# A change to a kernel

A Trainium2 kernel in raw Bass. Each change is traced through the code before it is run; then its result is given, and at the end why.

## The inputs

From the reference program:

~~~python
kernel_name = 'mk_gnn_preln_d1_gnn_r8_af5081'
_drawn_inputs = setup_inputs
def setup_inputs(seed: int=0):
    np.random.seed(seed)
    _w = jnp.asarray
    def _rec_inputs():
        import jax
        import jax.numpy as jnp
        _gk = jax.random.key(seed)
        x = -0.000202 + 1 * jax.random.normal(jax.random.fold_in(_gk, 1), (12500, 128), jnp.float32)
        src = jax.random.randint(jax.random.fold_in(_gk, 2), (200000,), 0, 12500, jnp.int32)
        dst = jax.random.randint(jax.random.fold_in(_gk, 3), (200000,), 0, 12500, jnp.int32)
        _o = jnp.argsort(dst, stable=True)
        src = src[_o]
        dst = dst[_o]
        return (x, src, dst)
    x, src, dst = _rec_inputs()
    def _L0_gnn_setup():
        import jax, jax.numpy as jnp
        import numpy as np
        N, E, F, H, L = (6250, 75000, 128, 128, 5)
        key = jax.random.key(seed)
        ks = jax.random.split(key, 16)
        s = 1.0 / np.sqrt(H)
        u = lambda k, shape: jax.random.uniform(k, shape, jnp.float32, -s, s)
        return {'x': jax.random.normal(ks[0], (N, F), jnp.float32), 'edge_index': jax.random.randint(ks[1], (2, E), 0, N, jnp.int64), 'enc_w1': u(ks[2], (H, F)), 'enc_b1': u(ks[3], (H,)), 'enc_w2': u(ks[4], (H, H)), 'enc_b2': u(ks[5], (H,)), 'conv_w': u(ks[6], (L, H, H)), 'gru_wih': u(ks[7], (3 * H, H)), 'gru_whh': u(ks[8], (3 * H, H)), 'gru_bih': u(ks[9], (3 * H,)), 'gru_bhh': u(ks[10], (3 * H,)), 'dec_w1': u(ks[11], (H, H)), 'dec_b1': u(ks[12], (H,)), 'dec_w2': u(ks[13], (F, H)), 'dec_b2': u(ks[14], (F,))}
    _L0_gnn_all = _L0_gnn_setup()
    _L0_gnn_in = {k: v for k, v in _L0_gnn_all.items() if k in ('enc_w1', 'enc_b1', 'enc_w2', 'enc_b2', 'conv_w', 'gru_wih', 'gru_whh', 'gru_bih', 'gru_bhh', 'dec_w1', 'dec_b1', 'dec_w2', 'dec_b2')}
    del _L0_gnn_all
    return {'x': x, 'src': src, 'dst': dst, 'L0_gnn_enc_w1': _L0_gnn_in['enc_w1'], 'L0_gnn_enc_b1': _L0_gnn_in['enc_b1'], 'L0_gnn_enc_w2': _L0_gnn_in['enc_w2'], 'L0_gnn_enc_b2': _L0_gnn_in['enc_b2'], 'L0_gnn_conv_w': _L0_gnn_in['conv_w'], 'L0_gnn_gru_wih': _L0_gnn_in['gru_wih'], 'L0_gnn_gru_whh': _L0_gnn_in['gru_whh'], 'L0_gnn_gru_bih': _L0_gnn_in['gru_bih'], 'L0_gnn_gru_bhh': _L0_gnn_in['gru_bhh'], 'L0_gnn_dec_w1': _L0_gnn_in['dec_w1'], 'L0_gnn_dec_b1': _L0_gnn_in['dec_b1'], 'L0_gnn_dec_w2': _L0_gnn_in['dec_w2'], 'L0_gnn_dec_b2': _L0_gnn_in['dec_b2']}
def setup_inputs(seed=0):
    import zlib
    import numpy as np
    out = dict(_drawn_inputs(seed))
    spreads = {}
    factors = {'L0_gnn_enc_w1': 3.444,
     'L0_gnn_enc_b1': 5.835,
     'L0_gnn_enc_w2': 3.867,
     'L0_gnn_enc_b2': 9.198,
     'L0_gnn_conv_w': 4.2,
     'L0_gnn_gru_wih': 2.715,
     'L0_gnn_gru_whh': 21.298,
     'L0_gnn_gru_bih': 200.0,
     'L0_gnn_gru_bhh': 200.0,
     'L0_gnn_dec_b1': 8.0,
     'L0_gnn_dec_b2': 4.985}
    for name, (base, spread) in spreads.items():
        noise = np.random.default_rng([zlib.crc32(name.encode()), seed]).standard_normal(out[name].shape)
        drawn = base * np.exp(spread * noise) if base else spread * noise
        out[name] = jnp.asarray(drawn.astype(out[name].dtype))
    for name, factor in factors.items():
        out[name] = (out[name] * factor).astype(out[name].dtype)
    return out
~~~

## The kernel

This version passes the check below. Parts that the changes do not touch are left out, as marked.

~~~python
from contextlib import ExitStack
import concourse.bass as bass
from concourse import mybir
P = 128
F32 = mybir.dt.float32
F32R = mybir.dt.float32r
BF16 = mybir.dt.bfloat16
FP16 = mybir.dt.float16
U8 = mybir.dt.uint8
I16 = mybir.dt.int16
I32 = mybir.dt.int32
ALU = mybir.AluOpType
ACT = mybir.ActivationFunctionType
AX_X = mybir.AxisListType.X
N_NODES = 12500
N_EDGES = 200000
LAYERS = 5
# ... lines 18 to 20 left out
CHUNK = 512
J = CHUNK // P
CHUNKS = -(-N_NODES // CHUNK)
LAST = CHUNKS - 1
LAST_J = -(-(N_NODES - LAST * CHUNK) // P)
NODES_PAD = LAST * CHUNK + LAST_J * P
BLOCKS = NODES_PAD // P
TILES = -(-N_EDGES // P)
GT = 8
GROUPS = -(-TILES // GT)
GROUP_NODES = NODES_PAD // GROUPS
# ... lines 32 to 37 left out
STEPS = CHUNK // GROUP_NODES
ITER_TILES = STEPS * GT
TAIL_GROUPS = GROUPS - LAST * STEPS
# ... lines 41 to 43 left out
SUM_COLS = CHUNK + MARGIN
DENSE_CHUNKS = 13
PAIRS = LAST - DENSE_CHUNKS
EARLY = 12
FIRST_PAIRS = 6
FIRST_STRIPS = (7, 8, 9, 10, 11, 6)
PIECE = 7
PIECES = BLOCKS // PIECE
UNITS = ((0, 4), (4, 7))
FIRST_PORTIONS = ((0, 2, 3, 4, 5, 6, 1), (0, 1, 2, 4, 5, 3, 6))
AHEAD, FRONT = (0, 6), (8, 12)
# ... lines 55 to 62 left out
QUARTER = 128
# ... lines 64 to 66 left out
PAIR_NODES = 2 * SUB
# ... lines 68 to 70 left out
G_LAST = 7
TAIL_SETS = CHUNK_SETS // TAIL_GROUPS
LAYER_STEPS = GROUPS - DENSE_CHUNKS * STEPS
LAYER_PIECES = DENSE_CHUNKS * PIECES
# ... lines 75 to 83 left out
assert GROUP_NODES * GROUPS == NODES_PAD and GROUPS % SLOTS == 0 and STEPS == 2 * SLOTS and TAIL_GROUPS == SLOTS
# ... lines 85 to 87 left out
assert sorted(sum(STEP_PIECES, ())) == list(range(PIECES)) and LAST % (2 * X_PARTS) == 0
W_ENC1, W_ENC2, W_IH, W_HH, W_DEC1, W_DEC2, W_CONV = 0, 1, 2, 5, 8, 9, 10
W_BLOCKS = W_CONV + LAYERS
B_ENC1, B_ENC2, B_IH, B_HH, B_DEC1 = 0, 1, 2, 5, 8
B_COLS = 9
R, Z, N = 0, 1, 2
# ... lines 94 to 101 left out
def in_stages(*stages, between=None):
    for number in range(CHUNKS + len(stages) - 1):
        for s in reversed(range(len(stages))):
            chunk = number - s
            if stages[s] and 0 <= chunk <= LAST:
                stages[s](chunk, LAST_J if chunk == LAST else J)
# ... lines 108 to 110 left out
    if not isinstance(value, int) or value > 0:
        engine.wait_ge(semaphore, value)
class Stage:
    def __init__(self, number):
        self.number = number
        self.layer = max(0, number - 1)
        self.building, self.first_strips = number == 0, number == 1
        self.c0 = EARLY if self.building else 0 if self.first_strips else DENSE_CHUNKS
        first = (0, 0) if self.first_strips else (self.c0 - 1, STEPS - 1)
        end = (FIRST_PAIRS, 0) if self.first_strips else (LAST, TAIL_GROUPS - 1)
        self.n_strips = 0 if self.building else FIRST_PAIRS if self.first_strips else DENSE_CHUNKS
        self.groups = [divmod(g, STEPS) for g in range(first[0] * STEPS + first[1], end[0] * STEPS + end[1] + 1)]
        self.halves = 2 * (end[0] + 1) - (2 * first[0] + first[1] // SLOTS)
        self.staged = end[0] + 1 - first[0]
        self.moves = FIRST_PAIRS + 1 if self.first_strips else LAST - self.c0
        self.old_loads = ((EARLY + 1, 0) if self.building else (FIRST_PAIRS, FIRST_PAIRS) if self.first_strips
                          else (DENSE_CHUNKS + 1, PAIRS))
        earlier = [Stage(n) for n in range(number)]
        self.v = LAST - EARLY + 1 if self.first_strips else self.layer * CHUNKS
        self.group = sum(len(e.groups) for e in earlier) - (first[0] * STEPS + first[1])
        self.half = sum(e.halves for e in earlier) - (2 * first[0] + first[1] // SLOTS)
        self.iteration = sum(e.staged for e in earlier) - first[0]
        self.moved = sum(e.moves for e in earlier)
        self.move0 = self.moved + (1 if self.first_strips else -self.c0)
        self.strips = sum(e.n_strips for e in earlier)
        self.old = [sum(e.old_loads[i] for e in earlier) for i in range(2)]
        self.tiles_before = [sum(tiles_of(c, s) for e in earlier for c, s in e.groups if s % SLOTS == slot) for slot in range(SLOTS)]
        if number > 1:
            self.spread_gru()
    def pieces_to(self, step):
# ... lines 141 to 147 stand in the diff
    def strip_end(self, i):
        return next(t for t in range(-1, LAYER_STEPS) if self.pieces_to(t) >= (i + 1) * PIECES)
    def spread_gru(self):
        ready = [(self.strip_end(i) + 2, i) for i in range(DENSE_CHUNKS)]
        ready += [((d + 1) * STEPS + (2 if d < PAIRS - 1 else 1), DENSE_CHUNKS + d) for d in range(PAIRS)]
        self.gru_at, at = {}, -3
        for step, chunk in sorted(ready) + [(LAYER_STEPS, LAST)]:
            at = self.gru_at[chunk] = max(step, at + 3)
        self.order = sorted(self.gru_at, key=lambda chunk: self.gru_at[chunk])
        for i in range(DENSE_CHUNKS - 1):
# ... lines 158 to 164 stand in the diff
            return c * (2 * 16 * GT) + (self.gathered(at, s) - at * 2 * 16 * GT)
        slot = s % SLOTS
        return 16 * (self.tiles_before[slot] + sum(tiles_of(*g) for g in self.groups if g <= (c, s) and g[1] % SLOTS == slot))
    def strip_chunk(self, i):
        return FIRST_STRIPS[i] if self.first_strips else i
    def number_of(self, chunk):
        if self.layer == 0:
            if chunk >= EARLY:
                return chunk - EARLY
            return self.v + (2 * FIRST_STRIPS.index(chunk) if chunk in FIRST_STRIPS else 2 * chunk + 1)
        return self.order.index(chunk)
    def piece(self, i, p):
        if self.number > 1 and isinstance(i, int) and i == 0:
            return 2 * FIRST_PORTIONS[min(1, self.layer - 1)][p // 2] + p % 2
        return p
    def unit(self, i, p, u):
        return (i + self.strips) * STRIP_UNITS + (p * len(UNITS) + u)
    def pieces_loaded(self, i, p):
        return (i + self.strips) * (16 * PIECES // 2) + 16 * (p // 2 + 1)
    def old_loaded(self, d, kind):
        return d * 16 + 16 * (self.old[kind] + 1)
def gnn(nc, x, src, dst, dst_next, firsts, group_firsts, dst_rows, windows, weights, biases, dec_b2, out):
    table = [nc.dram_tensor(f"table{i}", (NODES_PAD, 2 * H), F32, kind="Internal").ap() for i in range(2)]
    states = nc.dram_tensor("states", (CHUNKS, P, CHUNK), F32, kind="Internal").ap()
    adjacency = nc.dram_tensor("adjacency", (4 * DENSE_CHUNKS, P, BLOCKS * QUARTER), U8, kind="Internal").ap()
    sums = nc.dram_tensor("sums", (NODES_PAD + DUMP_ROWS, H), F32, kind="Internal").ap()
    def chunk_rows(rows, c, j):
        if j == J:
            return rows[0:LAST * CHUNK, :].rearrange("(c j p) f -> c p j f", p=P, j=J)[c, :, :, :]
        return rows[LAST * CHUNK:NODES_PAD, :].rearrange("(j p) f -> p j f", p=P)
# ... lines 195 to 197 left out
    with ctx:
# ... lines 199 to 221 left out
        running = sb("running", [P, SUM_COLS])
        chunk_sum = sb("chunk_sum", [P, CHUNK])
        strip_sum = sb("strip_sum", [P, CHUNK])
        h_old = [sb("h_old0", [P, CHUNK]), sb("h_old1", [P, CHUNK])]
# ... lines 226 to 318 left out
        r_ps, z_ps = ps("r_ps"), ps("z_ps")
        four_ps = ctx.enter_context(nc.psum_tensor("four_ps", [P, 4 * CHUNK], F32))
        hn_ps, table_ps, dec_ps, strip_ps = (four_ps[:, i * CHUNK:(i + 1) * CHUNK] for i in range(4))
        four_banks = four_ps[:, :].rearrange("p (b e) -> p b e", b=4)
        tr_ps, enc1_ps, enc2_ps = r_ps, z_ps, hn_ps
# ... lines 324 to 361 left out
        agg_added = sem("agg_added")
        chunk_moved = sem("chunk_moved")
        h_loaded = [sem("h_loaded0"), sem("h_loaded1")]
        gates_ps = sem("gates_ps")
        gates_rz = sem("gates_rz")
        cand = sem("cand")
# ... lines 368 to 393 left out
        g_src = [sem(f"g_src{i}") for i in range(LAYERS)]
        g_gathered = [sem(f"g_gathered{i}") for i in range(LAYERS)]
        g_step = [sem(f"g_step{i}") for i in range(LAYERS)]
        g_product = [sem(f"g_product{i}") for i in range(LAYERS)]
        g_scattered = [sem(f"g_scattered{i}") for i in range(LAYERS)]
# ... lines 399 to 402 left out
        def wblock(k):
            return w[:, k * H:(k + 1) * H]
        def choose(engine, general, building, strips, layers):
# ... lines 406 to 408 left out
            with engine.Else():
                building(Stage(0))
                strips(Stage(1))
                for number in range(2, LAYERS + 1):
                    layers(Stage(number))
        @block.sync
        def _(sp):
            for to, of in ((dst_i, dst), (first_i, firsts), (group_firsts_i, group_firsts), (dst_next_all, dst_next)):
                sp.dma_start(to, of).then_inc(edges_loaded, 16)
# ... lines 418 to 440 left out
            for c in range(CHUNKS):
                j = LAST_J if c == LAST else J
# ... lines 443 to 451 left out
            def load_old(c, j, buffer, last_use):
# ... lines 453 to 455 left out
                sp.dma_start(h_old[buffer][:, 0:j * P], states[c, :, 0:j * P]).then_inc(h_loaded[buffer], 16)
            def new_state(layer, v, n, c, j):
                if layer < LAYERS - 1:
# ... lines 459 to 461 left out
            def new_table(layer, v, n, c, j):
                if layer < LAYERS - 1:
# ... lines 464 to 484 left out
            def building(k):
# ... lines 486 to 508 left out
                load_old(LAST, LAST_J, 0, v)
# ... lines 510 to 517 left out
            def next_portion(k, portion):
                if k.layer < LAYERS - 1:
# ... lines 520 to 522 left out
            def strips(k):
                c0, n_strips = k.c0, k.n_strips
                def step_pieces(i, s):
                    for p in STEP_PIECES[s]:
                        if p + 2 < PIECES:
                            load_piece(k, i, p + 2)
                        elif i < n_strips - 1:
# ... lines 530 to 532 left out
                def iteration(i):
                    v = i * 2 + (k.v - 2)
                    for s in range(STEPS):
# ... lines 536 to 548 left out
                        if s == 6 and i == 0:
                            new_state(0, k.v - 1, None, LAST, LAST_J)
                            load_old(k.strip_chunk(0), J, 0, k.v - 1)
                            new_table(0, k.v - 1, None, LAST, LAST_J)
# ... lines 553 to 571 left out
            def layers(k):
                layer, c0 = k.layer, k.c0
                last_layer = layer == LAYERS - 1
                following = None if last_layer else Stage(k.number + 1)
                def load_after(i, p):
# ... lines 577 to 579 left out
                    elif following:
                        load_piece(following, i - DENSE_CHUNKS, p)
                def states_and_tables(step):
                    for chunk, t in k.active(step):
                        v, n, j = k.v + k.order.index(chunk), k.order.index(chunk), LAST_J if chunk == LAST else J
                        if t == 4:
                            new_state(layer, v, n, chunk, j)
                            if chunk < DENSE_CHUNKS - 1:
                                load_old(chunk + 1, J, 0, v)
                            if chunk == DENSE_CHUNKS - 1:
                                load_old(LAST, LAST_J, 0, v)
                            if DENSE_CHUNKS <= chunk < LAST - 1:
                                load_old(chunk + 1, J, 1, v)
                        if t == (7 if last_layer else 5):
                            new_table(layer, v, n, chunk, j)
                load_old(0, J, 0, k.v - 1)
                for i, p in k.pieces_at(-1):
                    load_after(i, p)
                for step in range(LAYER_STEPS + G_LAST):
                    if step < LAYER_STEPS:
                        for i, p in k.pieces_at(step):
# ... lines 601 to 607 left out
                    if step == k.gru_at[DENSE_CHUNKS - 1] + 5:
                        next_portion(k, 3)
                next_portion(k, 6)
            def general():
                def one_chunk(layer, c, j):
# ... lines 613 to 616 left out
                    sp.dma_start(h_old[0][:, 0:j * P], states[c, :, 0:j * P]).then_inc(h_loaded[0], 16)
# ... lines 618 to 620 left out
                for layer in range(LAYERS):
# ... lines 622 to 628 left out
                    one_chunk(layer, LAST, LAST_J)
# ... lines 630 to 632 left out
        def _(pool):
# ... lines 634 to 642 left out
            const(nc.gpsimd.iota(h_old[0][:, 0:KEYS].bitcast(I32), pattern=[[1, KEYS]], base=1, channel_multiplier=0))
# ... lines 644 to 663 left out
            def gather_half(k, c, half, steps):
                pool.wait_ge(src_staged, c * 2 + (k.half + half + 1))
                pool.sem_inc(turns[0], 1)
                for s in steps:
                    slot = s % SLOTS
                    wait(pool, summed, c * STEPS + (k.group + s - SLOTS + 1))
# ... lines 670 to 695 left out
            def general():
# ... lines 697 to 708 left out
                for layer in range(LAYERS):
# ... lines 710 to 717 left out
        def _(act):
            for to, of in ((src_i, src), (w[:, :], weights), (b[:, :], biases), (b2_row, dec_b2)):
                act.dma_start(to, of).then_inc(loaded, 16)
# ... lines 721 to 750 left out
            def gates(v, j):
                n = j * P
                act.wait_ge(gates_ps, 4 * v + 1)
                wait(act, gru, 5 * v)
                nc.scalar.activation(gate_r[:, 0:n], r_ps[:, 0:n], ACT.Sigmoid, bias=b_rz[:, R:R + 1]).then_inc(gates_rz, 1)
                act.wait_ge(gates_ps, 4 * v + 2)
                nc.scalar.activation(gate_z[:, 0:n], z_ps[:, 0:n], ACT.Sigmoid, bias=b_rz[:, Z:Z + 1]).then_inc(gates_rz, 1)
            def candidate(v, j):
                n = j * P
                act.wait_ge(gru, 5 * v + 2)
                nc.scalar.activation(gate_n[:, 0:n], pre_n[:, 0:n], ACT.Tanh, bias=b[:, B_IH + N:B_IH + N + 1]).then_inc(cand, 1)
# ... lines 762 to 776 left out
            def count_edges(i, q):
# ... lines 778 to 785 left out
                to = quarter_counts[:, u, :].rearrange("p (k d) -> p k d", d=QUARTER)[:, :, at:at + PAIR_NODES]
                of = four_banks[:, q % 2 * 2:q % 2 * 2 + 2, 0:KEYS]
                nc.scalar.activation(to.rearrange("p k (b d) -> p b k d", d=SUB), of.rearrange("p b (k d) -> p b k d", d=SUB),
                                     ACT.Copy).then_inc(counts_out, 1)
            def building(k):
                def iteration(i):
                    has_gru = not (isinstance(i, int) and i == 0)
                    v = i + (k.v - 1)
                    for s in range(STEPS):
# ... lines 795 to 798 left out
                        if has_gru and s == 1:
                            gates(v, J)
                        if has_gru and s == 4:
                            make_table(v, J, r_ps)
# ... lines 803 to 807 left out
                for s in range(TAIL_GROUPS):
# ... lines 809 to 812 left out
                    if s == 1:
                        gates(v, J)
                make_table(v, J, r_ps)
            def expand(k, i, p):
                for u, (a, e) in enumerate(UNITS):
# ... lines 818 to 821 left out
                    to = counts[:, p % 2, a:e, :].rearrange("p k (q d) -> p k q d", d=QUARTER)
                    nc.scalar.activation(to, of, ACT.Copy).then_inc(expanded, 1)
# ... lines 824 to 826 left out
            def chunk_step(layer, t, v, n, j):
                last_layer = layer == LAYERS - 1
                if t == 1:
                    gates(v, j)
# ... lines 831 to 838 left out
            def strips(k):
                def middle(i, s, v):
                    if s == 0 and i > 0:
                        strip_done(k, i - 1)
                    if i == 0 and 2 <= s <= 5:
                        chunk_step(0, s - 1, k.v - 1, None, LAST_J)
# ... lines 845 to 851 left out
                    v = i * 2 + (k.v - 2)
                    for s in range(STEPS):
                        pieces = STEP_PIECES[s]
                        for p in pieces[:-1]:
                            expand(k, i, p)
                        if len(pieces) > 1:
                            middle(i, s, v)
                        expand(k, i, pieces[-1])
                        if len(pieces) == 1:
                            middle(i, s, v)
                strip_done(k, k.n_strips - 1)
                v = k.v + 2 * (k.n_strips - 1)
                chunk_step(0, 4, v - 1, None, J)
                chunk_step(0, 1, v, None, J)
                chunk_step(0, 2, v, None, J)
                chunk_step(0, 1, v + 1, None, J)
                chunk_step(0, 4, v, None, J)
                chunk_step(0, 2, v + 1, None, J)
                chunk_step(0, 4, v + 1, None, J)
            def layers(k):
                layer = k.layer
                following = None if layer == LAYERS - 1 else Stage(k.number + 1)
                def widen(i, p):
                    if i < DENSE_CHUNKS:
                        expand(k, i, p)
                    else:
                        expand(following, 0, p)
                    if p == 0 and i > 0:
                        strip_done(k, i - 1)
# ... lines 881 to 890 stand in the diff
                for step in range(LAYER_STEPS):
                    for i, p in k.pieces_at(step):
                        widen(i, p)
                    if not following and step == LAYER_STEPS - LIGHT:
                        strip_done(k, DENSE_CHUNKS - 1)
                    gru_steps(step)
                for step in range(LAYER_STEPS, LAYER_STEPS + G_LAST):
                    gru_steps(step)
            def general():
                def one_chunk(layer, c, j):
                    v = c + layer * CHUNKS
                    gates(v, j)
                    candidate(v, j)
                    if layer < LAYERS - 1:
                        make_table(v, j)
                    else:
                        relu_state(v, c, j)
                        relu_first(c, j)
                        sigmoid_out(c, j)
                for layer in range(LAYERS):
                    one_chunk(layer, 0, J)
                    with act.Fori(1, LAST) as c:
                        one_chunk(layer, c, J)
                    one_chunk(layer, LAST, LAST_J)
            choose(act, general, building, strips, layers)
        @block.vector
        def _(dve):
            n_prep = [0]
            def done(instruction):
# ... lines 920 to 937 left out
            done(ops.tensor_copy(key_cols, h_old[0][:, 0:KEYS].bitcast(I32)))
# ... lines 939 to 951 left out
            done(stats_of(LAST, LAST_J))
# ... lines 953 to 1043 left out
            def stage(k, c):
                wait(dve, selected, c * STEPS + k.group)
                ops.tensor_copy(dst_stage[:, :], dst_rel[:, bass.ds(c * ITER_TILES, ITER_TILES)]).then_inc(dst_staged, 1)
                dve.wait_ge(dst_staged, c + (k.iteration + 1))
            def select(k, c, s):
                wait(dve, placed, c * STEPS + (k.group + s - 1))
# ... lines 1050 to 1053 left out
            def select_next(k, c, s, end):
                if s + 1 < STEPS:
                    if not (isinstance(c, int) and c == LAST and s + 1 >= end):
# ... lines 1057 to 1064 left out
            def combine(k, c, s):
                g = c * STEPS + (k.group + s)
# ... lines 1067 to 1072 left out
            def add(k, c, s, sum_used=None):
                g = c * STEPS + (k.group + s)
                part = placed_ps[s % 2]
                dve.wait_ge(placed, g + 1)
                wait(dve, agg_added, 2 * g)
                at = s * GROUP_NODES
                if s == 0:
                    if sum_used is not None:
                        dve.wait_ge(gates_ps, 4 * sum_used + 4)
                    whole = CHUNK - MARGIN
                    ops.tensor_tensor(chunk_sum[:, whole:CHUNK], running[:, whole:CHUNK], part[:, 0:MARGIN], ALU.add).then_inc(chunk_moved, 1)
                    ops.tensor_copy(chunk_sum[:, 0:whole], running[:, 0:whole]).then_inc(chunk_moved, 1)
                    dve.wait_ge(chunk_moved, c * 2 + 2 * k.move0)
                    ops.tensor_tensor(running[:, 0:MARGIN], running[:, CHUNK:SUM_COLS], part[:, MARGIN:OLD], ALU.add).then_inc(agg_added, 1)
                else:
                    cols = running[:, at - MARGIN:at + MARGIN]
                    ops.tensor_tensor(cols, cols, part[:, 0:OLD], ALU.add).then_inc(agg_added, 1)
                ops.tensor_copy(running[:, at + MARGIN:at + MARGIN + GROUP_NODES], part[:, OLD:WINDOW]).then_inc(agg_added, 1)
# ... lines 1091 to 1095 left out
            def add_first_dense(k, c):
                g = (c - 1) * STEPS + (k.group + STEPS - 1)
                dve.wait_ge(placed, g + 1)
                wait(dve, agg_added, 2 * g)
                ops.tensor_copy(running[:, 0:MARGIN], placed_ps[(STEPS - 1) % 2][:, OLD:WINDOW]).then_inc(agg_added, 2)
            def add_second_dense(k, c):
                g = c * STEPS + k.group
                dve.wait_ge(placed, g + 1)
                wait(dve, agg_added, 2 * g)
                ops.tensor_tensor(running[:, 0:MARGIN], running[:, 0:MARGIN], placed_ps[0][:, MARGIN:OLD], ALU.add).then_inc(agg_added, 1)
                ops.tensor_copy(running[:, MARGIN:MARGIN + GROUP_NODES], placed_ps[0][:, OLD:WINDOW]).then_inc(agg_added, 1)
            def add_restart(k, sum_used):
                dve.wait_ge(placed, k.group + 1)
                dve.wait_ge(agg_added, 2 * k.group)
                dve.wait_ge(gates_ps, 4 * sum_used + 4)
                ops.tensor_copy(chunk_sum[:, 0:LAST_J * P], running[:, 0:LAST_J * P]).then_inc(chunk_moved, 2)
                dve.wait_ge(chunk_moved, 2 * k.move0)
                ops.tensor_copy(running[:, 0:OLD - MARGIN], placed_ps[0][:, MARGIN:OLD]).then_inc(agg_added, 1)
                ops.tensor_copy(running[:, MARGIN:MARGIN + GROUP_NODES], placed_ps[0][:, OLD:WINDOW]).then_inc(agg_added, 1)
            def before_candidate(v, j, hn=hn_ps, i_n=r_ps):
                n = j * P
                dve.wait_ge(gates_rz, 2 * v + 1)
                dve.wait_ge(gates_ps, 4 * v + 3)
                wait(dve, cand, v)
                ops.scalar_tensor_tensor(out=pre_n[:, 0:n], in0=hn[:, 0:n], scalar=b[:, B_HH + N:B_HH + N + 1],
                                         in1=gate_r[:, 0:n], op0=ALU.add, op1=ALU.mult).then_inc(gru, 1)
                dve.wait_ge(gru, 5 * v + 1)
                dve.wait_ge(gates_ps, 4 * v + 4)
                ops.tensor_tensor(pre_n[:, 0:n], pre_n[:, 0:n], i_n[:, 0:n], ALU.add).then_inc(gru, 1)
            def after_candidate(layer, v, n, j, h):
                to = j * P
                dve.wait_ge(cand, v + 1)
                if layer == LAYERS - 1:
                    wait(dve, dec2_done, n)
                ops.tensor_tensor(diff[:, 0:to], h[:, 0:to], gate_n[:, 0:to], ALU.subtract).then_inc(gru, 1)
                dve.wait_ge(gru, 5 * v + 3)
                dve.wait_ge(gates_rz, 2 * v + 2)
                ops.tensor_tensor(diff[:, 0:to], diff[:, 0:to], gate_z[:, 0:to], ALU.mult).then_inc(gru, 1)
                dve.wait_ge(gru, 5 * v + 4)
                if layer < LAYERS - 1:
                    dve.wait_ge(table_sum, v + CHUNKS)
                    dve.wait_ge(state_stored, 16 * (v + CHUNKS))
                else:
                    dve.wait_ge(state_stored, 16 * CHUNKS * LAYERS)
                    dve.wait_ge(table_sum, CHUNKS * LAYERS)
                    wait(dve, relu_ready, n)
                ops.tensor_tensor(h_new[:, 0:to], diff[:, 0:to], gate_n[:, 0:to], ALU.add).then_inc(gru, 1)
            def add_bias(n, j):
                dve.wait_ge(dec2_done, n + 1)
                dve.wait_ge(table_stored, 16 * CHUNKS * LAYERS)
# ... lines 1146 to 1159 left out
            def building(k):
                c0 = k.c0
                def iteration(i):
# ... lines 1163 to 1165 left out
                    for s in range(STEPS):
# ... lines 1167 to 1172 left out
                        elif first and s == 1:
# ... lines 1174 to 1178 left out
                        if not first and s == 2:
                            before_candidate(v, J, r_ps, z_ps)
                        if not first and s == 3:
                            after_candidate(0, v, None, J, h_old[0])
                        if not first and s == 5:
                            low_halves(v + CHUNKS, J, r_ps)
# ... lines 1185 to 1202 left out
                for s in range(TAIL_GROUPS):
# ... lines 1204 to 1208 left out
                    if s == 2:
                        before_candidate(v, J, r_ps, z_ps)
                    if s == 3:
                        add(k, LAST, s)
                        after_candidate(0, v, None, J, h_old[0])
                    for t in range(TAIL_SETS // 2, TAIL_SETS):
                        one_hots(EARLY, TAIL_SETS * s + t)
                low_halves(v + CHUNKS, J, r_ps)
            def chunk_step(layer, t, v, n, j, h):
                last_layer = layer == LAYERS - 1
# ... lines 1219 to 1228 left out
            def strips(k):
                def iteration(i):
                    v = i * 2 + (k.v - 2)
                    for s in range(STEPS):
# ... lines 1233 to 1235 left out
                        elif s > 0 or i > 0:
                            add_previous(k, i, s, sum_used=k.v - 1 if i < 2 else v - 1)
                        combine(k, i, s)
                        if i == 0 and 2 <= s <= 5:
                            chunk_step(0, s - 1, k.v - 1, None, LAST_J, h_old[0])
                        if i > 1 and s < 3:
                            chunk_step(0, s + 4, v - 1, None, J, h_old[1])
                        if i > 0 and s < 7:
                            chunk_step(0, s, v, None, J, h_old[0])
                        if i > 0 and s > 4:
                            chunk_step(0, s - 4, v + 1, None, J, h_old[1])
# ... lines 1247 to 1256 left out
                chunk_step(0, 4, v - 1, None, J, h_old[1])
                for t in (2, 3, 4):
                    chunk_step(0, t, v, None, J, h_old[0])
                for t in (2, 3, 4):
                    chunk_step(0, t, v + 1, None, J, h_old[1])
            def layers(k):
                layer, c0 = k.layer, k.c0
                def gru_steps(step):
                    for chunk, t in k.active(step):
                        h = h_old[0 if chunk < DENSE_CHUNKS or chunk == LAST else 1]
                        chunk_step(layer, t, k.v + k.order.index(chunk), k.order.index(chunk), LAST_J if chunk == LAST else J, h)
# ... lines 1268 to 1273 left out
                for step in range(LAYER_STEPS):
# ... lines 1275 to 1278 left out
                    elif step == 1:
                        add_second_dense(k, c)
                    else:
                        add_previous(k, c, s, sum_used=k.v + k.order.index(c - 2) if c > c0 + 1 else k.v - 1)
                    if step < LAYER_STEPS - 1:
                        combine(k, c, s)
                        gru_steps(step)
                    else:
                        gru_steps(step)
                        combine(k, c, s)
                        add(k, c, s)
                for step in range(LAYER_STEPS, LAYER_STEPS + G_LAST):
                    gru_steps(step)
            def general():
                def one_tile(layer, t):
# ... lines 1294 to 1296 left out
                    elif layer > 0:
# ... lines 1298 to 1318 left out
                def one_chunk(layer, c, j):
# ... lines 1320 to 1324 left out
                    after_candidate(layer, v, c, j, h_old[0])
                    if layer < LAYERS - 1:
# ... lines 1327 to 1330 left out
                for layer in range(LAYERS):
# ... lines 1332 to 1339 left out
                    one_chunk(layer, LAST, LAST_J)
            choose(dve, general, building, strips, layers)
        @block.tensor
        def _(pe):
            mm = nc.tensor.matmul
            pe.wait_ge(consts, N_CONSTS)
            for i in range(FIRST_COLS):
                pe.wait_ge(hot_limits, i + 1)
                for d in range(DENSE_CHUNKS):
                    last = mm(agg_ps[0][:, d:d + 1], before_limit[i % 2][:, d * P:(d + 1) * P], ones_bf[:, :],
# ... lines 1350 to 1352 left out
            mm(dec_ps[:, 0:H], ones_all[0:1, :], b2_row, start=True, stop=True).then_inc(b2_sum, 1)
            def rows_of(target, lhs, weight, j):
                for t in range(j):
                    last = mm(target[:, t * H:(t + 1) * H], lhs[:, t * P:(t + 1) * P], weight, start=True, stop=True)
# ... lines 1357 to 1363 left out
            def first_product(c, j):
# ... lines 1365 to 1367 left out
                mm(enc1_ps[:, 0:n], wblock(W_ENC1), xT[:, 0:n], start=True, stop=True).then_inc(enc1_done, 1)
            def second_product(c, j):
# ... lines 1370 to 1372 left out
                mm(enc2_ps[:, 0:n], wblock(W_ENC2), encT[:, 0:n], start=True, stop=True).then_inc(enc2_done, 1)
            def first_table(c, j):
                pe.wait_ge(h0_ready, c + 1)
                wait(pe, table_out, c)
                rows_of(table_ps, first_states[c % 2], wblock(W_CONV), j).then_inc(table_sum, 1)
            in_stages(transposes, first_product, second_product, first_table)
            pe.wait_ge(keys_made, 1)
            for i in range(N_FLAGS):
                last = mm(agg_ps[1][0:1, 0:1], flags[:, i:i + 1], ones_all[:, 0:1], start=(i == 0), stop=(i == N_FLAGS - 1))
# ... lines 1382 to 1390 left out
            def sum_group(k, c, s):
                g = c * STEPS + (k.group + s)
# ... lines 1393 to 1396 left out
                wait(pe, agg_added, 2 * (g - 1))
                for t in range(n_tiles):
                    last = mm(agg_ps[s % 2][:, 0:2 * H], selection[:, s % 2, t, :], messages[:, slot, t, :, :].rearrange("p i f -> p (i f)"),
                              start=(t == 0), stop=(t == n_tiles - 1), skip_group_check=True)
                last.then_inc(summed, 1)
            def place_group(k, c, s):
                pe.wait_ge(combined, c * STEPS + (k.group + s + 1))
                mm(placed_ps[s % 2], rows[:, :], place[:, :], start=True, stop=True, skip_group_check=True).then_inc(placed, 1)
            def gates(v, j, a, complete, h, h_ready):
                n = j * P
                pe.wait_ge(*h_ready)
                wait(pe, gates_rz, 2 * v)
                wait(pe, cand, v)
                for gate, bank in ((R, r_ps), (Z, z_ps)):
                    mm(bank[:, 0:n], wblock(W_HH + gate), h[:, 0:n], start=True, stop=False)
                pe.wait_ge(*complete)
                for gate, bank in ((R, r_ps), (Z, z_ps)):
                    mm(bank[:, 0:n], wblock(W_IH + gate), a[:, 0:n], start=False, stop=True).then_inc(gates_ps, 1)
                mm(hn_ps[:, 0:n], wblock(W_HH + N), h[:, 0:n], start=True, stop=True).then_inc(gates_ps, 1)
            def gate_n_input(v, j, a):
                n = j * P
                pe.wait_ge(gates_rz, 2 * v + 1)
                mm(r_ps[:, 0:n], wblock(W_IH + N), a[:, 0:n], start=True, stop=True).then_inc(gates_ps, 1)
            def early_gates(v, a, complete, h, h_ready):
                pe.wait_ge(*h_ready)
                wait(pe, gates_rz, 2 * v)
                wait(pe, cand, v)
                pe.wait_ge(table_out, v + CHUNKS)
                for gate, bank in ((R, r_ps), (Z, z_ps)):
                    mm(bank[:, :], wblock(W_HH + gate), h[:, :], start=True, stop=False)
                pe.wait_ge(*complete)
                for gate, bank in ((R, r_ps), (Z, z_ps)):
                    mm(bank[:, :], wblock(W_IH + gate), a[:, :], start=False, stop=True).then_inc(gates_ps, 1)
            def early_candidate(v, a, h):
                pe.wait_ge(gates_rz, 2 * v + 1)
                mm(r_ps[:, :], wblock(W_HH + N), h[:, :], start=True, stop=True).then_inc(gates_ps, 1)
                pe.wait_ge(gates_rz, 2 * v + 2)
                mm(z_ps[:, :], wblock(W_IH + N), a[:, :], start=True, stop=True).then_inc(gates_ps, 1)
            def make_table(layer, v, j, rows=table_ps):
                pe.wait_ge(gru, 5 * v + 5)
                pe.wait_ge(table_out, v + CHUNKS)
                rows_of(rows, h_new, wblock(W_CONV + layer + 1), j).then_inc(table_sum, 1)
            def decode_first(n, j):
                pe.wait_ge(relu_ready, n + 1)
                wait(pe, decT_ready, n)
                mm(table_ps[:, 0:j * P], wblock(W_DEC1), relu_h[:, 0:j * P], start=True, stop=True).then_inc(dec1_done, 1)
            def decode_second(n, j):
                pe.wait_ge(decT_ready, n + 1)
                wait(pe, dec_biased, n)
                rows_of(dec_ps, decT, wblock(W_DEC2), j).then_inc(dec2_done, 1)
            def build_counts(i, a):
                pe.wait_ge(hot, i * CHUNK_SETS + (a + 1))
                for t in range(SET):
                    if t % 2 == 0:
                        wait(pe, counts_out, i * CHUNK_PAIRS + (a * SET_PAIRS + t // 2 - 1))
                    last = mm(four_banks[:, t, 0:KEYS], low_hot[:, a % 2, t, :], key_hot[:, a % 2, t, :], start=True, stop=True)
                    if t % 2 == 1:
                        last.then_inc(built, 1)
            def building(k):
                def iteration(i):
                    first = isinstance(i, int) and i == 0
                    v = i + (k.v - 1)
                    for s in range(STEPS):
# ... lines 1460 to 1462 left out
                        if first and s == 0:
                            place_group(k, k.c0 - 1, STEPS - 1)
                        if not first and s == 2:
                            early_candidate(v, chunk_sum, h_old[0])
                        for a in range(s * STEP_SETS, (s + 1) * STEP_SETS):
                            build_counts(i, a)
                        if not first and s == 1:
                            early_gates(v, chunk_sum, (chunk_moved, i * 2 + 2 * k.moved), h_old[0], (h_loaded[0], i * 16 + 16 * k.old[0]))
                        if not first and s == 4:
                            make_table(0, v, J, r_ps)
                        place_group(k, i + k.c0, s)
# ... lines 1474 to 1478 left out
                for s in range(TAIL_GROUPS):
                    sum_group(k, LAST, s)
                    if s == 2:
                        early_candidate(v, chunk_sum, h_old[0])
                    for a in range(s * TAIL_SETS, (s + 1) * TAIL_SETS):
                        build_counts(EARLY, a)
                        if s == 3 and a == s * TAIL_SETS + 1:
                            place_group(k, LAST, s)
                    if s == 1:
                        early_gates(v, chunk_sum, (chunk_moved, 2 * (k.moved + EARLY)), h_old[0], (h_loaded[0], 16 * (k.old[0] + EARLY)))
                    if s < 3:
                        place_group(k, LAST, s)
                make_table(0, v, J, r_ps)
            def sum_piece(k, i, p):
                at_first = isinstance(i, int) and i == 0
                for u, (a, e) in enumerate(UNITS):
# ... lines 1495 to 1501 left out
                    for at in range(a, e):
                        block = k.piece(i, p) * PIECE + at
                        for half in range(2):
                            last = mm(strip_ps, parts[:, block, half, :], counts[:, p % 2, at, :],
                                      start=(p == 0 and at == 0 and half == 0), stop=(p == PIECES - 1 and at == PIECE - 1 and half == 1))
                    last.then_inc(unit_used, 1)
            def chunk_step(k, t, kind, d, v, n):
                last_layer = k.layer == LAYERS - 1
                a = (strip_sum, chunk_sum)[kind]
                if t == 1:
                    complete = ((strip_out, d + (k.strips + 1)), (chunk_moved, d * 2 + 2 * (k.move0 + k.c0 + 1)))[kind]
                    gates(v, J, a, complete, h_old[kind], (h_loaded[kind], k.old_loaded(d, kind)))
# ... lines 1514 to 1519 left out
            def strips(k):
                def last_chunk_step(t, v):
                    if t == 1:
                        gates(v, LAST_J, chunk_sum, (chunk_moved, 2 * k.move0), h_old[0], (h_loaded[0], 16 * k.old[0]))
                    if t == 2:
                        gate_n_input(v, LAST_J, chunk_sum)
                    if t == 4:
                        make_table(0, v, LAST_J)
                for i in range(FIRST_PAIRS):
                    v = i * 2 + (k.v - 2)
                    for s in range(STEPS):
# ... lines 1531 to 1534 left out
                        if i == 0:
                            last_chunk_step(s - 1, k.v - 1)
                        if i > 1 and s < 3:
                            chunk_step(k, s + 4, 1, i - 2, v - 1, None)
                        if i > 0 and s < 7:
                            chunk_step(k, s, 0, i - 1, v, None)
                        if i > 0 and s > 4:
                            chunk_step(k, s - 4, 1, i - 1, v + 1, None)
                        if i > 0 or s > 0:
                            for p in STEP_PIECES[s]:
                                sum_piece(k, i, p)
                        place_group(k, i, s)
                d = FIRST_PAIRS - 1
                v = k.v + 2 * d
                sum_group(k, FIRST_PAIRS, 0)
                place_group(k, FIRST_PAIRS, 0)
                chunk_step(k, 4, 1, d - 1, v - 1, None)
                chunk_step(k, 1, 0, d, v, None)
                chunk_step(k, 2, 0, d, v, None)
                chunk_step(k, 1, 1, d, v + 1, None)
                chunk_step(k, 4, 0, d, v, None)
                chunk_step(k, 2, 1, d, v + 1, None)
                chunk_step(k, 4, 1, d, v + 1, None)
            def layers(k):
                layer, c0 = k.layer, k.c0
                last_layer = layer == LAYERS - 1
                following = None if last_layer else Stage(k.number + 1)
                def sum_pieces(pieces):
                    for i, p in pieces:
                        if i < DENSE_CHUNKS:
# ... lines 1565 to 1573 stand in the diff
                        (decode_first(n, LAST_J) if last_layer else make_table(layer, v, LAST_J))
# ... lines 1575 to 1581 stand in the diff
                        elif chunk < DENSE_CHUNKS:
                            chunk_step(k, t, 0, chunk, k.v + n, n)
                        else:
                            chunk_step(k, t, 1, chunk - DENSE_CHUNKS, k.v + n, n)
                sum_pieces(k.pieces_at(-1))
# ... lines 1587 to 1601 stand in the diff
                def one_tile(layer, t):
                    pe.wait_ge(g_step[layer], G_STEPS * t + 2)
                    mm(agg_ps[0][:, 0:P], ones_all[:, :], tile_diag, start=True, stop=True).then_inc(g_product[layer], 1)
                    pe.wait_ge(g_step[layer], G_STEPS * t + 4)
                    mm(agg_ps[1][:, 0:H], tile_equal, tile_messages, start=True, stop=True).then_inc(g_product[layer], 1)
                def one_chunk(layer, c, j):
                    v = layer * CHUNKS + c
                    pe.wait_ge(g_rows, 16 * (v + 1))
                    wait(pe, g_agg, v)
                    for t in range(j):
                        last = nc.tensor.transpose(agg_ps[0][:, t * P:(t + 1) * P], sum_rows[:, t * H:(t + 1) * H], identity[:, :])
                    last.then_inc(g_turned, 1)
                    gates(v, j, chunk_sum, (g_agg, v + 1), h_old[0], (h_loaded[0], 16 * (v + 1)))
                    gate_n_input(v, j, chunk_sum)
                    if layer < LAYERS - 1:
                        make_table(layer, v, j)
                    else:
                        decode_first(c, j)
                        decode_second(c, j)
                for layer in range(LAYERS):
                    one_tile(layer, 0)
                    with pe.Fori(1, TILES) as t:
                        one_tile(layer, t)
                    one_chunk(layer, 0, J)
                    with pe.Fori(1, LAST) as c:
                        one_chunk(layer, c, J)
                    one_chunk(layer, LAST, LAST_J)
            choose(pe, general, building, strips, layers)
BUILD_ROOM = (PORTIONS - 2) * PORTION * 2 * H
ROOM = (BLOCKS * 2 * H + 2 * PIECE * CHUNK + 2 * PIECE * CHUNK // 4 + SLOTS * GT * 2 * H + 2 * GT * ROWS)
def kernel(x, src, dst, L0_gnn_enc_w1, L0_gnn_enc_b1, L0_gnn_enc_w2, L0_gnn_enc_b2, L0_gnn_conv_w, L0_gnn_gru_wih,
# ... lines 1633 to 1652 left out
    blocks += [np.asarray(L0_gnn_conv_w)[layer] for layer in range(LAYERS)]
# ... lines 1654 to 1671 left out
    result = run_bass_kernel_spmd(nc, [{f"in_{k}": a for k, a in arrays.items()}], core_ids=[0])
    return result.results[0]["out"][:N_NODES]
~~~

## The check

Each version is built for the chip and then run in the instruction-level simulator with its race detector on. The run must end, and the outputs must be finite and agree with the reference within bounds. A version can fail by a data race, a semaphore race, a deadlock, NaN or inf, wrong values, a read of memory that it has not written, or a refusal by the build. The simulator fills memory that was never written with NaN and refuses most reads of bytes that still belong to an earlier tile.

## Change 1, to the kernel above

~~~diff
--- before.py
+++ after.py
@@ -141,7 +141,7 @@
         kind, end = min(1, self.layer - 1), LAYER_STEPS - LIGHT
         if step < end:
             return FRONT[kind] + -(-(LAYER_PIECES - FRONT[kind]) * (step + 1) // end)
-        return LAYER_PIECES + (0 if self.layer == LAYERS - 1 else min(AHEAD[1], step + 1 - end))
+        return LAYER_PIECES + (0 if self.layer == LAYERS - 1 else min(AHEAD[1], 2 * (step + 1 - end)))
     def pieces_at(self, step):
         before = AHEAD[min(1, self.layer - 1)] if step < 0 else self.pieces_to(step - 1)
         return [divmod(m, PIECES) for m in range(before, self.pieces_to(step))]
@@ -158,7 +158,14 @@
             assert self.gru_at[i] + 1 <= self.strip_end(i + 1)
         assert self.gru_at[LAST - 1] + 3 == self.gru_at[LAST] == LAYER_STEPS
     def active(self, step):
-        return [(chunk, step - self.gru_at[chunk] + 1) for chunk in self.order if 1 <= step - self.gru_at[chunk] + 1 <= G_LAST]
+        result = []
+        for chunk in self.order:
+            t = step - self.gru_at[chunk] + 1
+            if chunk == LAST - 1 and t >= 3:
+                result += [(chunk, 3), (chunk, 4)] if t == 3 else [(chunk, t + 1)] if t < G_LAST else []
+            elif 1 <= t <= G_LAST:
+                result += [(chunk, t)]
+        return result
     def gathered(self, c, s):
         if not isinstance(c, int):
             at = self.c0 + 1
@@ -881,10 +888,10 @@
                 def gru_steps(step):
                     active = k.active(step)
                     for chunk, t in active:
-                        if t != 3:
+                        if t != 3 or step == LAYER_STEPS - 1:
                             chunk_step(layer, t, k.v + k.order.index(chunk), k.order.index(chunk), LAST_J if chunk == LAST else J)
                     for chunk, t in active:
-                        if t == 3:
+                        if t == 3 and step != LAYER_STEPS - 1:
                             chunk_step(layer, t, k.v + k.order.index(chunk), k.order.index(chunk), LAST_J if chunk == LAST else J)
                 for i, p in k.pieces_at(-1):
                     widen(i, p)
@@ -1565,9 +1572,20 @@
                             sum_piece(k, i, p)
                         else:
                             sum_piece(following, 0, p)
+                def last_hidden(v):
+                    n = LAST_J * P
+                    pe.wait_ge(h_loaded[0], k.old_loaded(DENSE_CHUNKS, 0))
+                    pe.wait_ge(gates_rz, 2 * v)
+                    pe.wait_ge(cand, v)
+                    for gate, bank in ((R, r_ps), (Z, z_ps)):
+                        mm(bank[:, 0:n], wblock(W_HH + gate), h_old[0][:, 0:n], start=True, stop=False)
+                    mm(hn_ps[:, 0:n], wblock(W_HH + N), h_old[0][:, 0:n], start=True, stop=True)
                 def last_chunk_step(t, v, n):
                     if t == 1:
-                        gates(v, LAST_J, running, (agg_added, 2 * (k.group + GROUPS)), h_old[0], (h_loaded[0], k.old_loaded(DENSE_CHUNKS, 0)))
+                        to = LAST_J * P
+                        pe.wait_ge(agg_added, 2 * (k.group + GROUPS))
+                        mm(r_ps[:, 0:to], wblock(W_IH + R), running[:, 0:to], start=False, stop=True).then_inc(gates_ps, 1)
+                        mm(z_ps[:, 0:to], wblock(W_IH + Z), running[:, 0:to], start=False, stop=True).then_inc(gates_ps, 2)
                     if t == 2:
                         gate_n_input(v, LAST_J, running)
                     if t == 4:
@@ -1575,7 +1593,7 @@
                     if t == 5 and last_layer:
                         decode_second(n, LAST_J)
                 def gru_steps(step):
-                    for chunk, t in k.active(step):
+                    for chunk, t in sorted(k.active(step), key=lambda entry: entry[0] != LAST):
                         n = k.order.index(chunk)
                         if chunk == LAST:
                             last_chunk_step(t, k.v + n, n)
@@ -1587,15 +1605,16 @@
                 sum_group(k, c0 - 1, STEPS - 1)
                 for step in range(LAYER_STEPS):
                     c, s = c0 + step // STEPS, step % STEPS
+                    if step == LAYER_STEPS - 1:
+                        gru_steps(step)
+                        last_hidden(k.v + LAST)
                     sum_group(k, c, s)
                     if step == 0:
                         place_group(k, c0 - 1, STEPS - 1)
-                    if step == LAYER_STEPS - 1:
-                        place_group(k, c, s)
-                    gru_steps(step)
-                    sum_pieces(k.pieces_at(step))
                     if step < LAYER_STEPS - 1:
-                        place_group(k, c, s)
+                        gru_steps(step)
+                        sum_pieces(k.pieces_at(step))
+                    place_group(k, c, s)
                 for step in range(LAYER_STEPS, LAYER_STEPS + G_LAST):
                     gru_steps(step)
             def general():
~~~

### Trace

1. The hunks, in order.
- `pieces_to`: after step `end = LAYER_STEPS - LIGHT`, pieces of the next layer's strip 0 advance two per step, capped at `AHEAD[1]` = 6.
- `active`: chunk `LAST - 1` does t=3 and t=4 in one step, and its later t values come one step earlier. Sync, ACT, DVE and PE read this list.
- ACT `gru_steps`: at step `LAYER_STEPS - 1`, t=3 is no longer deferred.
- PE `last_hidden` is new: it writes `r_ps`, `z_ps` and `hn_ps` from `h_old[0]`. `last_chunk_step` t=1 keeps only the `W_IH` products, and `gates_ps` rises by 1 and then 2.
- PE `gru_steps`: LAST goes first.
- PE main loop: at the last step the order is gru_steps, last_hidden, sum_group, place_group, with no sum_pieces.

2. Numbers. CHUNKS = 25, LAST = 24, LAST_J = 2, NODES_PAD = 12544, BLOCKS = 98, PIECES = 14, GROUPS = 196, STEPS = 8. LAYER_STEPS = 196 - 104 = 92, and LAYER_PIECES = 182. The assert fixes `gru_at[23]` = 89 and `gru_at[24]` = 92.

3. `active` by hand. Chunk 23: step 89 gives t=1, step 90 t=2, step 91 (3),(4), step 92 t=5, step 93 t=6, step 94 t=7, step 95 nothing. Each t from 1 to 7 appears once. LAST runs t=1..7 at steps 92..98, and the loops reach 98. Sync still sees t=4 (`new_state`) and t=5 or 7 (`new_table`) once each. A middle chunk follows the unchanged arithmetic.

4. Is a piece lost because PE drops `sum_pieces` at step 91? In the passing code, `min(6, step + 1 - end)` at step 91 is min(6, LIGHT). The following layer starts at `AHEAD[1]` = 6, so a complete strip 0 needs LIGHT >= 6. The new counts are 2, 4, 6 at `end`, `end+1`, `end+2`, and `end+2` <= 88. `pieces_at(91)` is therefore empty on ACT, PE and sync alike. In the last layer the value stays 182, also empty.

5. Does the faster pace alter `strip_end` or `gru_at`? `strip_end(12)` asks for 182, reached at `end-1` by the unchanged branch, so the asserts and the order hold.

6. Can ACT and PE block each other over two ahead pieces per step? `expand` fills `counts[:, p % 2]`. At `end`, pieces 0 and 1 reuse buffers last used by strip 12's pieces 12 and 13, which PE sums by `end-1`. At `end+1`, pieces 2 and 3 need 0 and 1, summed at `end`. `strip_done(k, 12)` follows `expand(following, 0, 0)` at step `end`, as before. The dense part already averages over two pieces a step.

7. Do those pieces find their table portions? `FIRST_PORTIONS[1]` maps pieces 0..5 to portions 0, 1, 2. Only portions 3 and 6 have printed load places. The issue points for 0, 1, 2 and the waits in `sum_piece` lie in left-out lines, so this remains open and no failure follows from the print.

8. PE at step 91. `(23,4)` calls `make_table`, waiting on `gru` 5v+5 and `table_out` v+25. DVE runs `gru_steps(91)` before `combine(k, c, s)`, so `after_candidate` for 23 does not need the group that PE has not yet summed. It needs `cand` v+1 (ACT at step 90), plus the previous chunk's table sum and state store. DVE's preceding `add_previous` needs `placed` for step 90, which PE issued at step 90. No cycle appears.

9. In the last layer `(23,4)` is `decode_first`, waiting on `relu_ready` n+1. Would ACT run t=4 ahead of t=3 and hang? The guard `t != 3 or step == LAYER_STEPS - 1` puts 3 before 4 in the first loop at step 91, and the second loop then skips 3. The bodies of ACT t=3..7 and DVE t=4..7 are left out. With list order 3, 4, every producer still precedes its consumer by t.

10. `last_hidden(k.v + LAST)`: is v right? LAST is last in `order`, so n = 24. The waits are `h_loaded[0]` at `old_loaded(13, 0)`, the fourteenth kind-0 load of the layer, `gates_rz` >= 2v and `cand` >= v. Sync issues that load when chunk 12 reaches t=4. Its assigned step precedes chunk 23's t=4 by at least 3.

11. Are the overwritten banks free? `r_ps` was read by ACT's R sigmoid and by DVE's `pre_n + i_n`, and the latter's `gru` 5v+2 gates the tanh that raises `cand`. `hn_ps` was read by DVE's first op, earlier in that chain. `z_ps` was read before `gates_rz` reached 2v. The moved waits equal those in the old `gates`.

12. Is the open group in `r_ps` and `z_ps` disturbed before it closes? Between come `sum_group` (`agg_ps`) and `place_group` (`placed_ps`). Then step 92 runs LAST first, thanks to the sort, so the `start=False` products close the groups before chunk 23's t=5. The `r_ps` and `z_ps` tensors are not written in between. `make_table` and `decode_first` use `table_ps`, issued before `last_hidden`. By the Trainium skill's PSUM page, `first_mm` clears bits only in its own bank and the written quadrants, so starts elsewhere leave these sums alone. ACT or DVE reading `table_ps` meanwhile is in a different bank from `hn_ps`.

13. Does `hn_ps` reach DVE ordered, having no increment? DVE waits `gates_ps` 4v+3. R gives 4v+1 and Z gives 4v+3, and Z's matmul is issued after the hn one. The Trainium skill's TensorE page says MATMULs complete in program order, so the later increment covers it. ACT's waits for 4v+1 and 4v+2 are met by R and Z. `gate_n_input` brings 4v+4, so the next layer's base is unchanged.

14. `running` is read after `agg_added` >= 2(k.group + 196), raised by DVE's final `add` at step 91. PE issued sum and place for that group at step 91 without needing it. `sum_group(91)` waits for 2(g-1), the additions through g-2, already done at step 90.

15. PE LAST-first later. Step 92 needs only `agg_added`. At step 93, `gate_n_input` needs ACT's R sigmoid from step 92, behind ACT's t=5 of chunk 23, whose PE work is at step 92 or earlier. Step 94 has no LAST work on PE in the printed t values. No loop closes.

16. Operands: fp32 matmuls of 256 columns within one bank, SBUF inputs, and no new space. An increment of 2 has a DVE precedent, and nothing here forbids it on PE.

17. Weighing: no fault follows from the printed lines. The riskiest new access is `last_hidden` overwriting `r_ps` and `hn_ps` ahead of the last group. It is closed by `pe.wait_ge(cand, v)` with `pe.wait_ge(gates_rz, 2 * v)`. The remaining doubt is the unseen portion loads and their schedule. The forecast is that the version passes.

Verdict before the run: it passes the check (chance of passing: 84 in 100).

### Result

The version passed the check. It also gave the right result on a Trainium2 chip.

## Why change 1 passed

A near version deadlocked:

~~~text
DeadlockException: Deadlock detected!
simulate(): machine quiescent with 5 timeline(s) still parked — deadlock:
  The program has branches, so an instruction said to be still to come may never run.
  Core 0: PE is stuck at I-48808 (EventSemaphore, just before kernel.py:1449): relu_ready (Sem178) is 24 and must be >= 25. ACT I-6184 (Activation, kernel.py:776) would have added 1, but ACT has gone past it and it hasn't run.
[cut]
~~~

From that version to this one:

~~~diff
--- before.py
+++ after.py
@@ -892,5 +892,5 @@
                             chunk_step(layer, t, k.v + k.order.index(chunk), k.order.index(chunk), LAST_J if chunk == LAST else J)
                     for chunk, t in active:
-                        if t == 3 and step < LAYER_STEPS - 1:
+                        if t == 3 and step != LAYER_STEPS - 1:
                             chunk_step(layer, t, k.v + k.order.index(chunk), k.order.index(chunk), LAST_J if chunk == LAST else J)
                 for i, p in k.pieces_at(-1):
~~~

The place that could most easily have broken is the split of t=3 on ACT. `active` now gives `[(chunk, 3), (chunk, 4)]` for chunk 23 at step 91, so the first ACT loop takes t=3 there under `t != 3 or step == LAYER_STEPS - 1`. Every other t=3 must still run in the second loop. LAST starts at step 92 and has t=3 at step 94, in the tail loop, and `if t == 3 and step != LAYER_STEPS - 1` admits it.

The near version's `step < LAYER_STEPS - 1` excludes step 91 and also every later step. Neither loop then issues LAST's t=3. The message shows `relu_ready` at 24 where PE needs 25, which fits `pe.wait_ge(relu_ready, n + 1)` in `decode_first` with n = 24. The ACT body for t=3 is left out. That it raises `relu_ready` in the last layer is likely, from the message and the one differing line.

The code fixes the rule: the two guards must be exact complements for t=3 over steps 0 to 98. On PE, the advance work is protected by `pe.wait_ge(cand, v)` and by `pe.wait_ge(gates_rz, 2 * v)`. Putting LAST first closes the open groups sooner, but chunk 23's printed t=5 work writes only `dec_ps`, so no bank depends on that order. The Z product's increment of 2 follows the hn product, whose completion program order covers by the Trainium skill's TensorE page.

The trace in hindsight. Steps 10 to 13 decide the PE side soundly. Step 9 tested the ACT guards only at step 91. Step 15 stopped at PE having no LAST work at step 94, so ACT's LAST t=3 there, the fault of the near version, was never traced.

Step 6: "already averages over two pieces a step" is unsupported, because LIGHT is not printed. The assert that puts chunk 23 at step 89 needs `strip_end(12) + 2` <= 86, so `end` <= 85 and LIGHT >= 7. With LIGHT = 7 and FRONT 12 the average is 170/85, exactly 2 and not over it.

Step 10: "by at least 3", read of the load's issue, is false. The spacing puts it at step 89 at the latest, against step 91, so at least 2.

Steps 7 and 9 rested partly on left-out lines. The passing run settles the portion loads and the ACT order in the simulator. The correct chip result supports them there.

To carry over. When a schedule entry moves and a two-pass dispatch gets a guard for one step, check that the two guards together issue every entry exactly once, in the tail steps after the special step as well.
